# A change to a kernel

A Trainium2 kernel in raw Bass. Each change is traced through the code before it is run; then its result is given, and at the end why.

## The inputs

From the reference program:

~~~python
kernel_name = 'mk_gnn_preln_d4_gnn_r8_2ea745'
~~~

The reference program's inputs, by name, type and shape:

~~~text
x: float32 [12500, 64]
src: int32 [212500]
dst: int32 [212500]
edge_attr_64: float32 [212500, 64]
edge_attr_8: float32 [212500, 8]
edge_type_8: int32 [212500]
L0_gnn_W1: float32 [128, 128]
L0_gnn_b1: float32 [128]
L0_gnn_W2: float32 [128, 128]
L0_gnn_b2: float32 [128]
L0_gnn_W3: float32 [128, 64]
L0_gnn_b3: float32 [64]
L1_gnn_edge_matrix: float32 [8, 4096]
L1_gnn_w_ih: float32 [192, 64]
L1_gnn_w_hh: float32 [192, 64]
L1_gnn_b_ih: float32 [192]
L1_gnn_b_hh: float32 [192]
L2_gnn_pp_W1: float32 [64, 64]
L2_gnn_pp_b1: float32 [64]
L2_gnn_pp_W2: float32 [64, 64]
L2_gnn_pp_b2: float32 [64]
L2_gnn_pi_W1: float32 [128, 64]
L2_gnn_pi_b1: float32 [64]
L2_gnn_pi_W2: float32 [64, 64]
L2_gnn_pi_b2: float32 [64]
L2_gnn_pi_W3: float32 [64, 512]
L2_gnn_ii_W1: float32 [64, 64]
L2_gnn_ii_b1: float32 [64]
L2_gnn_ii_W2: float32 [64, 64]
L2_gnn_ii_b2: float32 [64]
L3_gnn_W1_l: float32 [64, 128]
L3_gnn_b1: float32 [128]
L3_gnn_W1_r: float32 [64, 128]
L3_gnn_W2_l: float32 [128, 64]
L3_gnn_b2: float32 [64]
L3_gnn_W2_r: float32 [128, 64]
~~~

## The kernel

This version passes the check below. Parts that the changes do not touch are left out, as marked.

~~~python
import concourse.bass as bass
from concourse import mybir
from contextlib import ExitStack
F32 = mybir.dt.float32
I32 = mybir.dt.int32
BF16 = mybir.dt.bfloat16
ALU = mybir.AluOpType
ACT = mybir.ActivationFunctionType
AX = mybir.AxisListType
P128 = 128
D = 64
H = 128
NT = 8
NBAS = 8
CE = 512
TL = CE // P128
W = 64
RING = 8
SL = 4
RP = RING // 2
GN = 512
GB = GN // P128
# ... lines 23 to 28 stand in the diff
    NP, CH = np_nodes, chunks
    ITERS = CH // RING
    PAIRS = CH // 2
    NB = NP // P128
    NG = NP // GN
    PASSES = -(-n_nodes // W)
    SG = -(-n_nodes // SN)
    assert ITERS > WAIT_TURNS + 4 and SG <= ITERS - WAIT_TURNS + 2 and (PASSES - 1) * W >= (SG - 1) * SN
    assert CH % RING == 0 and ITERS >= 3 and NG % 2 == 0 and NP >= n_nodes + W
    ctx = ExitStack()
    with ctx:
        def sb(name, shape, dt=F32):
            return ctx.enter_context(nc.sbuf_tensor(name, shape, dt))
        def sem(name):
            return ctx.enter_context(nc.semaphore(name))
        def dram(name, shape, dt=F32):
            return nc.dram_tensor(name, shape, dt, kind="Internal").ap()
        tab_g = dram("tab_g", [NP, H])
        tab_msg = dram("tab_msg", [NP * NT, D])
        tab_u = dram("tab_u", [NP, D])
        tab_v = dram("tab_v", [NP, D])
# ... lines 50 to 55 stand in the diff
        acc = sb("acc", [D + 1, NP])
        scr = sb("scr", [P128, NB * D])
        rel = sb("rel", [P128, CH * TL])
        src_i = sb("src_i", [P128, CH * TL], I32)
        row_i = sb("row_i", [P128, CH * TL], I32)
        first_f = sb("first_f", [P128, CH])
        base_f = sb("base_f", [P128, CH])
        base_n = sb("base_n", [P128, CH])
        node_pair = sb("node_pair", [P128, PAIRS])
        node_of = sb("node_of", [P128, CH])
        base_i = sb("base_i", [1, CH], I32)
# ... lines 67 to 69 left out
        passes_i = sb("passes_i", [1, 1], I32)
# ... lines 71 to 86 left out
        def gat(e, u):
            return gat2[:, u // 2, :, half(u)] if e == 2 else gat8[:, u]
# ... lines 89 to 122 left out
        rows_out = by_block(node_mem(1152, SB * H))
# ... lines 124 to 127 left out
        w_l0n = sb("w_l0n", [P128, H])
        w_l0m = sb("w_l0m", [H, H])
        w_l0o = sb("w_l0o", [H, D + 1])
        b_l0o = sb("b_l0o", [P128, D + 1])
        w_typ = sb("w_typ", [P128, NT * D])
# ... lines 133 to 141 left out
        b_c2 = sb("b_c2", [1, 2 * D])
        bpart = sb("bpart", [3, H], BF16)
        b_ii1 = sb("b_ii1", [P128, 1])
        raw = tT[:, :, :].rearrange("p s e -> p (s e)")
        r_pp2T, r_w1aT, r_w1bT, r_w2, r_iw1 = (raw[0:D, n * D:(n + 1) * D] for n in range(5))
# ... lines 147 to 152 stand in the diff
        r_parts = [outs[0:1, 1, n * D:(n + 1) * D].bitcast(BF16) for n in range(3)]
        PW = NBAS * CH * CE // (P128 * ITERS)
        assert PW * ITERS * P128 == NBAS * CH * CE and 2 * PW <= CE
        h_flat = h[:, :, :].rearrange("p b c -> p (b c)")
# ... lines 157 to 186 left out
        gru_of = Flow("gru", staged=1, turned=2, lifted=2, formed=3, shaped=3, mixed=2, ordered=20, normed=1, settled=1,
                      stored=32)
        sum_of = Flow("sum", staged=1, formed=1, ordered=17, settled=1, stored=16)
        conv_of = Flow("conv", staged=1, turned=2, lifted=2, formed=2, shaped=2, mixed=1, settled=1, stored=16)
        out_of = Flow("out", staged=1, turned=1, settled=1, stored=16)
        act_turn = sem("act_turn")
        pool_turn = sem("pool_turn")
        sp_turn = sem("sp_turn")
        pe_turn = sem("pe_turn")
# ... lines 196 to 200 left out
        x_added = sem("x_added")
        pair_normed = sem("pair_normed")
        rows_turned = sem("rows_turned")
        rows_lifted = sem("rows_lifted")
# ... lines 205 to 210 stand in the diff
        pair_loaded = [sem(f"pair_loaded{n}") for n in range(RP)]
        idx_ready = sem("idx_ready")
        selT_built = sem("selT_built")
        sel_built = sem("sel_built")
        sel_halved = sem("sel_halved")
        sel_summed = sem("sel_summed")
        agg_done = sem("agg_done")
# ... lines 218 to 236 left out
        def done(g, it, u, back=0):
            return g + it * RING + (u + 1 + RING - back)
        def done2(g, it, u, back=0):
            return g + it * RP + (u + 1 + RP - back)
        def done2_of(n, g, it, u, step, back=0):
            return g * n + it * (RP * n) + (u * n + step + 1 + RP * n - back)
        def done_of(n, g, it, u, step, back=0):
# ... lines 244 to 248 left out
        def at(name, loop, grp, n=0, back=0):
            before = START.get(name, 0) + sum(ADDS[name][k] * NG for k in LOOPS[:LOOPS.index(loop)])
# ... lines 251 to 259 left out
        def wait_stores(eng, loop):
            for n in range(GB):
                eng.wait_ge(stored[n], stores_by(loop, n))
        AFTER = ["T1", None]
        def flow_value(flow, name, turn0, g, n=0):
            return (turn0 + g) * flow.adds[name] + (n + 1)
        def wait_flow(eng, flow, name, turn0, g, n=0):
            eng.wait_ge(flow.sems[name], flow_value(flow, name, turn0, g, n))
        def wait_free(eng, flow, turn0, g):
            eng.wait_ge(flow.sems["stored"], (turn0 + g) * flow.adds["stored"] + 16)
        def wait_flow_end(eng, turn, flow, P):
# ... lines 271 to 276 stand in the diff
            return eng.value_load(passes_i[0:1, 0:1], min_val=1, max_val=PASSES)
        def bases_of(kind, c, count=RING):
# ... lines 279 to 284 stand in the diff
            peel = max(1, -(-last // ring))
            from_turn, pieces = nodes or (ITERS, [])
            def step(it, u, which, base):
                for lag, stage in which:
                    stage(it + (u - lag) // ring, (u - lag) % ring, base)
            def starts(first, steps):
                got = bases_of(kind, first * per, steps * per) if kind and steps > 0 else []
                return [got[n * per:(n + 1) * per] for n in range(max(steps, 0))] if kind else [None] * ring
            def pieces_at(it, u):
                for at_step, piece in pieces:
                    if at_step == u and (not isinstance(it, int) or it - from_turn < SG):
                        piece(it - from_turn)
            def turn(it, with_nodes):
                bases = starts(it * ring - base_lag, ring)
                for u in range(ring):
                    if with_nodes:
                        pieces_at(it, u)
                    step(it, u, stages, bases[u])
                if with_nodes:
                    pieces_at(it, ring)
# ... lines 305 to 346 left out
        FIRST_STORED = [(gru_of, w_ih[:, 0:3 * D], t["w_ih_T"]), (sum_of, w_ii2[0:D, :], t["ii_W2"]),
                        (conv_of, w_c1l[:, :], t["c1_Wl"]), (out_of, w_c2[:, D:2 * D], t["c2_Wr"])]
# ... lines 349 to 352 left out
        def _(sp):
# ... lines 354 to 359 left out
            sp.dma_start(w_l0n[D:D + 1, :], t["L0_b1"]).then_inc(loaded, 16)
            for u in range(SL):
                sp.dma_start(win[0:D, u, :], t["L0_W1"][D:2 * D, :]).then_inc(stored[u], 16)
            for flow, dst, src in FIRST_STORED:
                sp.dma_start(dst, src).then_inc(flow.sems["stored"], 16)
            sp.wait_ge(bias_split, 1)
            for a in range(3):
                sp.dma_start(bias_parts[a:a + 1, :], r_parts[a]).then_inc(bias_rt, 16)
# ... lines 368 to 373 stand in the diff
                with sp.Fori(0, NG // 2) as i:
                    for s in range(2):
                        sp.wait_ge(settled, at("settled", loop, i * 2 + s))
                        rows = outs[:, s, 0:GB * width * len(tables)].rearrange("p (k c) -> p k c", k=GB)
                        for n, table in enumerate(tables):
                            sp.dma_start(
                                table[bass.ds((i * 2 + s) * GN, GN), :].rearrange("(k p) c -> p k c", p=P128),
                                rows[:, :, n * width:(n + 1) * width]).then_inc(stored[s], 16)
            def windows(e, rows, table, width, extra, used):
                wait_stores(sp, AFTER[e])
                with sp.Fori(0, P) as p:
                    gp = sp.snap(p * CH)
                    sp.wait_ge(windowed, P * e + p + 1)
                    sp.sem_inc(sp_turn, 1)
                    with sp.Fori(0, ITERS) as it:
                        base = bases_of(mybir.EngineType.SP, it * RING)
                        for u in range(RING):
                            used(gp, it, u)
                            sp.sem_inc(sp_turn, 1)
                            for dst, src in extra:
                                sp.dma_start(dst[:, u % SL, :], src[:, bass.ds((it * RING + u) * CE, CE)]) \
                                  .then_inc(win_loaded[u], 16)
                            sp.dma_start(mov[rows, u % SL, :].bitcast(I32),
                                         t["dst_row"][:, bass.ds((it * RING + u) * CE, CE)].to_broadcast([D, CE])) \
                              .then_inc(win_loaded[u], 16)
                            sp.dma_start(win[rows, u % SL, 0:width], table[bass.ds(base[u], W), :]) \
                              .then_inc(win_loaded[u], 16)
            def used0(g, it, u):
                sp.wait_ge(mm1_done, done(g, it, u, SL))
            store_groups("T0", [tab_g], H)
            windows(0, slice(D, P128), tab_g, H, [(mov[0:D], t["ea64_T"])], used0)
            for j in range(NG):
                for k in range(GB):
                    rows = slice((j * GB + k) * (P128 * NT), (j * GB + k + 1) * (P128 * NT))
                    sp.wait_ge(msg_settled, j * GB + k + 1)
                    sp.dma_start(tab_msg[rows, :].rearrange("(p t) c -> p (t c)", t=NT), outs[:, k, :]) \
                      .then_inc(stored[k], 16)
            def store_rows(flow, g, turn0, tables, tile_):
                wait_flow(sp, flow, "settled", turn0, g)
                sp.sem_inc(sp_turn, 1)
# ... lines 414 to 425 stand in the diff
            with sp.Fori(0, P) as p:
                g = sp.snap(p * PAIRS)
                sp.wait_ge(windowed, P * 2 + p + 1)
                sp.sem_inc(sp_turn, 1)
                turn0 = sp.snap(p * SG)
                def load_turn(it, with_nodes):
                    base = bases_of(mybir.EngineType.SP, it * RING)
                    for u in range(RP):
                        sp.wait_ge(inter_done, done2(g, it, u, RP))
                        sp.sem_inc(sp_turn, 1)
                        sp.wait_ge(bas_spread, done2_of(NBAS, g, it, u, NBAS - 1, NBAS * RP))
                        sp.sem_inc(sp_turn, 1)
                        for s in range(2):
                            n = it * RING + (u * 2 + s)
                            rows = slice(s * D, (s + 1) * D)
                            sp.dma_start(mov[rows, u, :].bitcast(I32),
                                         t["dst_row"][:, bass.ds(n * CE, CE)].to_broadcast([D, CE])) \
                              .then_inc(pair_loaded[u], 16)
                            sp.dma_start(win[rows, u, rows], tab_v[bass.ds(base[u * 2 + s], W), :]) \
                              .then_inc(pair_loaded[u], 16)
                            sp.dma_start(bas[s * 3 * NBAS:(s + 1) * 3 * NBAS, u, :], parts[:, bass.ds(n * CE, CE)]) \
                              .then_inc(pair_loaded[u], 16)
                        if with_nodes and u == 1:
                            store_rows(sum_of, it - (WAIT_TURNS + 3), turn0, [tab_h], h_rows)
                with sp.Fori(0, WAIT_TURNS + 3) as it:
                    load_turn(it, False)
                with sp.Fori(WAIT_TURNS + 3, ITERS) as it:
# ... lines 453 to 460 stand in the diff
            made = [0]
            def const(ins):
                made[0] += 1
                ins.then_inc(consts, 1)
# ... lines 465 to 476 left out
            const(nc.gpsimd.iota(base_n[:, :].rearrange("p (t u) -> p t u", u=RING), pattern=[[SN, ITERS], [0, RING]],
                                 base=-(WAIT_TURNS - 1) * SN, channel_multiplier=0,
# ... lines 479 to 494 left out
            pool.sem_inc(sel_halved, RING)
            pool.sem_inc(sel_summed, RING)
            P = passes_of(pool)
            pool.wait_ge(normed, 5)
            nc.gpsimd.tensor_tensor(x[:, :, :], x[:, :, :], h[:, :, :], ALU.add).then_inc(residual, 1)
            with pool.Fori(0, P) as p:
                g = pool.snap(p * CH)
                first = pool.snap(p * ITERS)
                def load_piece(it):
                    pool.dma_start(piece, t["ea8_T"][:, bass.ds(it * PW, PW)]).then_inc(piece_in, 16)
                def split_piece(it):
                    pool.wait_ge(piece_in, (first + it) * 16 + 16)
                    pool.sem_inc(pool_turn, 1)
                    nc.gpsimd.tensor_copy(piece_parts[0], piece).then_inc(piece_order, 1)
                    pool.wait_ge(piece_order, (first + it) * 4 + 1)
                    nc.gpsimd.tensor_tensor(piece, piece, piece_parts[0], ALU.subtract).then_inc(piece_order, 1)
                    pool.wait_ge(piece_order, (first + it) * 4 + 2)
                    pool.sem_inc(pool_turn, 1)
                    nc.gpsimd.tensor_copy(piece_parts[1], piece).then_inc(piece_order, 1)
                    pool.wait_ge(piece_order, (first + it) * 4 + 3)
                    nc.gpsimd.tensor_tensor(piece_parts[2], piece, piece_parts[1], ALU.subtract).then_inc(piece_order, 1)
                    pool.wait_ge(piece_order, (first + it) * 4 + 4)
                    pool.sem_inc(pool_turn, 1)
# ... lines 518 to 520 left out
                def halve(it, u, _):
                    pool.wait_ge(sel_built, done(g, it, u))
                    pool.wait_ge(sel_summed, done(g, it, u, 2))
                    nc.gpsimd.tensor_tensor(sel_half[:, u % 2], sel(0, u)[:, 0:2, :], sel(0, u)[:, 2:4, :], ALU.add) \
                        .then_inc(sel_halved, 1)
                def add_up(it, u, _):
                    pool.wait_ge(sel_halved, done(g, it, u))
                    pool.wait_ge(agg_done, done(g, it, u, SL))
                    nc.gpsimd.tensor_tensor(sel_sum[:, u % SL, :], sel_half[:, u % 2, 0, :], sel_half[:, u % 2, 1, :],
                                            ALU.add).then_inc(sel_summed, 1)
                with pool.Fori(0, ITERS) as it:
                    load_piece(it)
                    for u in range(RING):
                        if u == RING // 2:
# ... lines 535 to 537 left out
                    pool.wait_ge(parts_out, (first + it) * 48 + 48)
                    pool.sem_inc(pool_turn, 1)
            def gather(e, table):
                with pool.Fori(0, P) as p:
                    g = pool.snap((P * GATHER[e] + p) * CH)
                    ga = pool.snap((P * e + p) * CH)
                    gi = pool.snap(p * PAIRS)
                    def stage(it, u, _):
                        pool.wait_ge(idx_ready, done(g, it, u))
                        if e != 2:
                            pool.wait_ge(agg_done, done(ga, it, u, RING))
                        elif u % 2 == 0:
# ... lines 550 to 555 stand in the diff
                            ).then_inc(gathered[u], 16)
                    chunk_loop(pool, [(0, stage)])
            pool.wait_ge(sums_turned, NG)
            nc.gpsimd.memset(acc[0:D, :], 0.0).then_inc(cleared, 1)
            wait_stores(pool, None)
            gather(1, tab_msg)
            wait_flow_end(pool, pool_turn, gru_of, P)
            gather(2, tab_u)
            wait_flow_end(pool, pool_turn, sum_of, P)
            gather(3, tab_h)
            wait_flow_end(pool, pool_turn, conv_of, P)
            gather(4, tab_q)
        @block.vector
        def _(dve):
            for s_, n in ((settled, START["settled"]), (idx_ready, RING), (selT_built, RING), (sel_built, RING),
                          (agg_added, RING), (hid1_ready, RING), (clipped2, RING),
                          (hid2_ready, RING), (z_done, NBAS * RP)):
                dve.sem_inc(s_, n)
# ... lines 574 to 608 left out
            P = passes_of(dve)
# ... lines 610 to 638 left out
            def set_windows(e, p):
# ... lines 640 to 650 left out
                if e == 2:
                    for s in range(2):
                        rows = slice(s * D, (s + 1) * D)
# ... lines 654 to 669 left out
                dve.sem_inc(windowed, 1)
            def edge_phase(e, make, pieces=None):
# ... lines 672 to 675 left out
                else:
                    dve.wait_ge(acc_cleared, P * ((e - 1) * SG))
                    dve.sem_inc(dve_turn, 1)
                    wait_flow_end(dve, dve_turn, [gru_of, sum_of, conv_of][e - 2], P)
# ... lines 680 to 682 left out
                with dve.Fori(0, P) as p:
                    set_windows(e, p)
                    turns = WAIT_TURNS + (2 if e == 2 else 1)
                    chunk_loop(dve, make(p), mybir.EngineType.DVE, ADD_LAG[e], per=2 if e == 2 else 1,
                               nodes=(turns, pieces(p)) if pieces else None)
                    if pieces:
                        dve.wait_ge(acc_cleared, P * ((e - 1) * SG) + p * SG + SG)
                        dve.sem_inc(dve_turn, 1)
            ADD_LAG = {0: 8, 1: 7, 2: 7, 3: 7, 4: 7}
            def add_stage(e, p, rows, banks):
                ga = dve.snap((P * e + p) * CH)
                def stage(it, u, base):
                    dve.wait_ge(agg_done, done(ga, it, u))
                    dve.wait_ge(agg_added, done(ga, it, u, 1))
# ... lines 697 to 700 left out
            def sel_stage(e, p):
                ga = dve.snap((P * e + p) * CH)
                def stage(it, u, _):
                    dve.wait_ge(agg_done, done(ga, it, u, depth(e)))
                    at_ = rel[:, bass.ds((it * RING + u) * TL, TL)]
# ... lines 706 to 717 left out
            def idx_stage(e, p, numbers):
                g = dve.snap((P * e + p) * CH)
                def stage(it, u, _):
                    dve.wait_ge(agg_done, done(g, it, u, RING))
# ... lines 722 to 724 left out
            def edge_mlp(p):
                g = dve.snap(p * CH)
                def soft(ready, softened, used, clip_src, soft_buf, hid_buf, bank0):
                    def stage(it, u, _):
                        dve.wait_ge(softened, done_of(2, g, it, u, 1))
                        dve.wait_ge(used, done(g, it, u, 2))
# ... lines 731 to 733 left out
                def clip(made, ready, clipped, soft_buf, bank0):
                    def stage(it, u, _):
                        dve.wait_ge(made, done(g, it, u))
                        dve.wait_ge(ready, done(g, it, u, 2))
# ... lines 738 to 740 left out
                def soft_of_size(it, u, _):
                    dve.wait_ge(softened1, done_of(2, g, it, u, 1))
                    dve.wait_ge(mm2_done, done(g, it, u, 2))
# ... lines 744 to 752 left out
            def interaction(p):
                g = dve.snap(p * PAIRS)
                ga = dve.snap((P * 2 + p) * CH)
# ... lines 756 to 766 left out
                def sel_pair(it, u, _):
                    dve.wait_ge(agg_done, done(ga, it, 2 * u + 1, SL))
                    for s in range(2):
                        at_ = rel[:, bass.ds((it * RING + (2 * u + s)) * TL, TL)]
# ... lines 771 to 782 left out
                def add_pair(it, u, base):
                    dve.wait_ge(agg_done, done(ga, it, 2 * u + 1))
                    for s in range(2):
                        dve.wait_ge(agg_added, done(ga, it, 2 * u + s, 1))
# ... lines 787 to 819 left out
            def norm_pair(i):
                blocks_i = slice(i * 2 * GB, (i + 1) * 2 * GB)
                rows, to = x[:, blocks_i, :], h[:, blocks_i, :]
# ... lines 823 to 843 left out
            dve.wait_ge(parts_out, P * (48 * ITERS))
            dve.sem_inc(dve_turn, 1)
# ... lines 846 to 855 left out
            def norm_group(flow, turn0, g, first, to, squares):
                ordered = flow.sems["ordered"]
                n = [first]
                def after(ins):
                    ins.then_inc(ordered, 1)
                    dve.wait_ge(ordered, flow_value(flow, "ordered", turn0, g, n[0]))
                    n[0] += 1
                rows = x[:, bass.ds(g * SB, SB), :]
                small = [P128, SB, D]
                dve.sem_inc(dve_turn, 1)
# ... lines 866 to 884 left out
            def gru_pieces(p):
# ... lines 886 to 895 left out
                def update(g):
# ... lines 897 to 904 left out
                    rows = x[:, bass.ds(g * SB, SB), :]
# ... lines 906 to 909 left out
                def rows_uv(g):
                    wait_flow(dve, f, "formed", t0_, g, 2)
                    wait_free(dve, f, t0_, g)
                    nc.vector.tensor_copy(rows_out, by_block(bank(3)[:, SN:SN + SB * H])).then_inc(f.sems["settled"], 1)
                return [(2, candidate), (3, update), (7, rows_uv)]
            def sum_pieces(p):
                t0_ = turn_base(2, p)
                f = sum_of
                def result(g):
                    wait_flow(dve, f, "formed", t0_, g)
                    clear_sums(2, t0_, g)
                    rows = x[:, bass.ds(g * SB, SB), :]
# ... lines 922 to 925 left out
                def norm3(g):
                    norm_group(f, t0_, g, 1, h[:, bass.ds(g * SB, SB), :], square2).then_inc(f.sems["settled"], 1)
                return [(2, result), (3, norm3)]
            def conv_pieces(p):
# ... lines 930 to 940 left out
                def rows_q(g):
# ... lines 942 to 944 left out
                    rows = x[:, bass.ds(g * SB, SB), :]
# ... lines 946 to 967 left out
        def _(act):
            for s_, n in ((softened1, 2 * RING), (softened2, 2 * RING), (sized1, RING), (hid_moved, RING), (inter_moved, RP),
                          (tanh_done, RP), (tan_ready, RP)):
                act.sem_inc(s_, n)
            P = passes_of(act)
# ... lines 973 to 985 left out
            def stage(loop):
                def step(j, s):
                    n = ADDS["settled"][loop] - 1
                    act.wait_ge(settled, at("settled", loop, j, n, back=2))
                    act.sem_inc(act_turn, 1)
                    nc.scalar.activation(stage_h[:, s], h[:, bass.ds(j * GB, GB), :], ACT.Copy).then_inc(staged, 1)
# ... lines 992 to 1001 left out
            with act.Fori(0, P) as p:
                g = act.snap(p * CH)
                def soften(clipped, softened, buf):
                    def stage_(it, u, _):
                        act.wait_ge(clipped, done(g, it, u))
# ... lines 1007 to 1010 left out
                def soften_size(it, u, _):
                    act.wait_ge(mm1_done, done(g, it, u))
                    act.wait_ge(hid1_ready, done(g, it, u, 2))
                    nc.scalar.activation(soft1[:, u % 2, :], bank(u % 2), ACT.Abs).then_inc(sized1, 1)
                    act.wait_ge(sized1, done(g, it, u))
# ... lines 1016 to 1019 left out
                def move(it, u, _):
                    act.wait_ge(hid_summed, done(g, it, u))
                    act.wait_ge(agg_done, done(g, it, u, 2))
# ... lines 1023 to 1037 left out
            def sums_whole(e, p):
                return act.snap((P * e + p) * CH)
            def take_sums(flow, ga, turn0, g, rows, to, with_h):
                chunks = g * RING + WAIT_TURNS * RING if not isinstance(g, int) or (g + WAIT_TURNS) * RING < CH else CH
                act.wait_ge(agg_added, ga + (chunks + RING))
                act.sem_inc(act_turn, 1)
                if with_h:
                    nc.scalar.activation(own_h, h[:, bass.ds(g * SB, SB), :], ACT.Copy)
                nc.scalar.activation(to[0:rows, :], acc[0:rows, bass.ds(g * SN, SN)], ACT.Copy) \
                    .then_inc(flow.sems["staged"], 1)
# ... lines 1048 to 1088 stand in the diff
                ga = act.snap((P * 2 + p) * CH)
                def move_inter(it, u, _):
                    act.wait_ge(inter_done, done2(g, it, u))
                    act.wait_ge(z_done, done2_of(NBAS, g, it, u, NBAS - 1, 2 * NBAS))
                    for s in range(2):
# ... lines 1094 to 1101 left out
                def move_tan(it, u, _):
                    act.wait_ge(tan_turned, done2(g, it, u))
                    act.wait_ge(agg_done, done(ga, it, 2 * u + 1, 4))
                    nc.scalar.activation(tan[:, u % 2], bank(5).rearrange("p (k c) -> p k c", k=TL), ACT.Copy) \
                        .then_inc(tan_ready, 1)
                turn0 = act.snap(p * SG)
# ... lines 1108 to 1118 stand in the diff
                          (inter_done, RP), (bas_spread, NBAS * RP), (weighed, NBAS * RP), (tan_turned, RP)):
                pe.sem_inc(s_, n)
            mm = nc.tensor.matmul
            pe.wait_ge(loaded, ALL_LOADED)
            pe.wait_ge(consts, N_CONSTS)
# ... lines 1124 to 1135 left out
            for flow, _, _ in FIRST_STORED:
                pe.wait_ge(flow.sems["stored"], 16)
            P = passes_of(pe)
# ... lines 1139 to 1143 left out
            def turn_h(loop):
                def step(j, s):
                    pe.wait_ge(staged, at("staged", loop, j))
                    pe.sem_inc(pe_turn, 1)
# ... lines 1148 to 1151 left out
            def sum_stage(e, p, width, values, n_values, banks, summed=agg_done):
                ga = pe.snap((P * e + p) * CH)
                def stage(it, u, _):
                    n_values(it, u)
                    pe.wait_ge(sel_built, done(ga, it, u))
                    if summed is agg_done:
                        pe.wait_ge(agg_added, done(ga, it, u, len(banks)))
# ... lines 1159 to 1170 left out
            with pe.Fori(0, P) as p:
                g = pe.snap(p * CH)
                def hid2_here(it, u):
                    pe.wait_ge(hid2_ready, done(g, it, u))
                def mm2(it, u, _):
                    pe.wait_ge(hid1_ready, done(g, it, u))
                    pe.wait_ge(hid2_ready, done(g, it, u, 2))
                    out_ = bank(2 + u % 2).rearrange("p (k c) -> p k c", k=TL)
                    mm(out_, ones_b[:, :], bpart[:, :].unsqueeze(1).to_broadcast([3, TL, H]), start=True, stop=False)
                    for k in range(TL):
                        last = mm(out_[:, k, :], hid1[:, u % 2, k * P128:(k + 1) * P128], w_l0m[:, :],
                                  start=False, stop=k == TL - 1)
                    last.then_inc(mm2_done, 1)
                def mm1(it, u, _):
                    pe.wait_ge(selT_built, done(g, it, u))
                    pe.wait_ge(hid1_ready, done(g, it, u, 2))
                    mm(bank(u % 2), win[:, u % SL, :], mov[:, u % SL, :], start=True, stop=True).then_inc(mm1_done, 1)
                def to_acc(it, u, _):
                    pe.wait_ge(hid_moved, done(g, it, u))
                    pe.wait_ge(agg_added, done(g, it, u, 2))
                    out_ = bank(6 + u % 2)[0:D + 1, 0:W]
                    pe.wait_ge(sel_summed, done(g, it, u))
                    mm(out_, b_l0o[:, :], sel_sum[:, u % SL, :], start=True, stop=False)
                    mm(out_, w_l0o[:, :], moved[:, u % 2, :], start=False, stop=True).then_inc(agg_done, 1)
                chunk_loop(pe, [
                    (1, mm1), (3, mm2), (6, to_acc),
# ... lines 1197 to 1204 stand in the diff
                               nodes=(WAIT_TURNS, pieces(pe.snap(p * SG))))
            def turn_sums(j):
                if j >= 2:
                    pe.wait_ge(x_added, j - 1)
# ... lines 1209 to 1228 left out
            pe.wait_ge(agg_added, P * CH + RING)
            pe.sem_inc(pe_turn, 1)
# ... lines 1231 to 1240 left out
            def gru_pieces(turn0):
                f = gru_of
                def turn_own(g):
                    wait_flow(pe, f, "staged", turn0, g)
                    pe.sem_inc(pe_turn, 1)
# ... lines 1246 to 1256 left out
                def turn_next(g):
                    wait_flow(pe, f, "normed", turn0, g)
                    pe.sem_inc(pe_turn, 1)
# ... lines 1260 to 1274 left out
            with pe.Fori(0, P) as p:
                g = pe.snap(p * PAIRS)
                gs = pe.snap(p * PAIRS + P * CH)
                ga = pe.snap((P * 2 + p) * CH)
                turn0 = pe.snap(p * SG)
                here = gathered_here(2, p)
                def inter_stage(it, u, _):
                    pe.wait_ge(selT_built, gs + it * RP + (u + 1 + RING))
# ... lines 1283 to 1303 left out
                def turn_tan(it, u, _):
                    pe.wait_ge(tanh_done, done2(g, it, u))
                    pe.sem_inc(pe_turn, 1)
                    pe.wait_ge(tan_ready, done2(g, it, u, 1))
                    pe.sem_inc(pe_turn, 1)
# ... lines 1309 to 1312 left out
                def sum_pair(it, u, _):
                    pe.wait_ge(tan_ready, done2(g, it, u))
                    pe.wait_ge(sel_built, done(ga, it, 2 * u + 1))
                    pe.wait_ge(agg_added, done(ga, it, 2 * u + 1, 2))
# ... lines 1317 to 1319 left out
                    last.then_inc(agg_done, 2)
                def result2(g):
                    wait_flow(pe, sum_of, "staged", turn0, g)
# ... lines 1323 to 1325 left out
                    last.then_inc(sum_of.sems["formed"], 1)
                chunk_loop(pe, [
# ... lines 1328 to 1330 left out
                    (3, spread(0)), (3, spread(1)), (4, weigh(6)), (4, weigh(7)), (6, sum_pair)], per=2,
                           nodes=(WAIT_TURNS + 2, [(1, result2)]))
            def conv_pieces(turn0):
                f = conv_of
                def turn_own(g):
                    wait_flow(pe, f, "staged", turn0, g)
                    pe.sem_inc(pe_turn, 1)
# ... lines 1338 to 1348 left out
                def turn_hid(g):
                    wait_flow(pe, f, "shaped", turn0, g, 1)
                    pe.sem_inc(pe_turn, 1)
# ... lines 1352 to 1363 left out
            def out_pieces(turn0):
                def turn_sum(g):
                    wait_flow(pe, out_of, "staged", turn0, g)
                    pe.sem_inc(pe_turn, 1)
# ... lines 1368 to 1370 left out
                    last.then_inc(out_of.sems["turned"], 1)
                return [(1, turn_sum)]
            plain(4, out_pieces)
def lay_out(i, RNG=RING):
# ... lines 1375 to 1388 left out
    def col(v):
        return np.ascontiguousarray(v.reshape(-1, 1))
    src, dst, typ = pad(a["src"], 0), pad(a["dst"], -1), pad(a["edge_type_8"], 0)
    first = np.concatenate([a["dst"][::CE], np.zeros(chunks - len(a["dst"][::CE]), a["dst"].dtype)])
    g = dict(
        x=np.concatenate([a["x"], np.zeros((npn - n, D), a["x"].dtype)]),
        src_em=edge_major(src), dst_em=edge_major(dst), typ_em=edge_major(typ),
# ... lines 1396 to 1425 left out
~~~

## The check

Each version is built for the chip and then run in the instruction-level simulator with its race detector on. The run must end, and the outputs must be finite and agree with the reference within bounds. A version can fail by a data race, a semaphore race, a deadlock, NaN or inf, wrong values, a read of memory that it has not written, or a refusal by the build. The simulator fills memory that was never written with NaN and refuses most reads of bytes that still belong to an earlier tile.

## Change 1, to the kernel above

~~~diff
--- before.py
+++ after.py
@@ -23,6 +23,10 @@
 SN = 256
 SB = SN // P128
 WAIT_TURNS = 5
+FETCHED = (RING - 1, TL - 1)
+SP_ROWS = 64
+FR = 8
+ACT_ROWS = P128 - SP_ROWS
 EPS = 1e-5
 CLIP = 40.0
 def build_gnn(nc, t, out, n_nodes, chunks, np_nodes):
@@ -50,6 +54,7 @@
         tab_h = dram("tab_h", [NP, D])
         tab_q = dram("tab_q", [NP, D])
         basis_parts = dram("basis_parts", [3, NBAS * CH * CE], BF16)
+        row_numbers_em = dram("row_numbers_em", [P128, CH * TL], I32)
         bias_parts = dram("bias_parts", [3, H], BF16)
         x = sb("x_nodes", [P128, NB, D])
         h = sb("h_nodes", [P128, NB, D])
@@ -147,6 +152,8 @@
         r_pp2b, r_pib1 = raw[0:D, 5 * D:5 * D + 1], raw[0:D, 5 * D + 1:5 * D + 2]
         r_wab = raw[0:D, 6 * D:8 * D]
         r_pib2 = raw[0:1, 8 * D:9 * D]
+        sp_list = w_l0m[0:1, 0:SP_ROWS].bitcast(I32)
+        act_list = w_l0n[0:1, 0:ACT_ROWS].bitcast(I32)
         r_b, r_bd = raw[0:1, 9 * D:11 * D], raw[0:1, 12 * D:14 * D]
         r_w3 = outs[0:D, 0, :]
         b_rz = outs[0:D + 1, 2, 0:2 * D]
@@ -205,6 +212,11 @@
         msg_formed = sem("msg_formed")
         msg_settled = sem("msg_settled")
         settled = sem("settled")
+        rows_kept = sem("rows_kept")
+        sp_listed = sem("sp_listed")
+        act_listed = sem("act_listed")
+        sp_fetched = sem("sp_fetched")
+        act_fetched = sem("act_fetched")
         stored = [sem(f"stored{n}") for n in range(GB)]
         win_loaded = [sem(f"win_loaded{n}") for n in range(RING)]
         gathered = [sem(f"gathered{n}") for n in range(RING)]
@@ -271,6 +283,7 @@
             eng.wait_ge(flow.sems["stored"], P * (SG * flow.adds["stored"]) + 16)
             eng.sem_inc(turn, 1)
         GATHER = {1: 0, 2: 1, 3: 2, 4: 3}
+        FETCH = {1: 0, 3: 1, 4: 2}
         WINDOW = {0: 0, 2: 1}
         def passes_of(eng):
             eng.wait_ge(counted, 1)
@@ -279,6 +292,26 @@
             return nc.values_load_multi_w_load_instructions(
                 base_i[0:1, bass.ds(c, count)], engines=[kind], min_val=0, max_val=NP - W,
                 skip_runtime_bounds_check_because="the starts are clamped when they are computed")[1]
+        def fetched_here(e, u, k):
+            return e in FETCH and (u, k) == FETCHED
+        def gathered_by(P, e, p, it, u):
+            per = {n: sum(not fetched_here(n, u, k) for k in range(TL)) for n in GATHER}
+            whole = sum(per[n] for n in GATHER if GATHER[n] < GATHER[e])
+            return P * (16 * ITERS * whole) + p * (16 * ITERS * per[e]) + it * (16 * per[e]) + 16 * per[e]
+        def list_rows(eng, e, it, first, count, to, listed):
+            u, k = FETCHED
+            numbers = row_numbers_em if e == 1 else t["src_em"]
+            col = it * (RING * TL) + (u * TL + k)
+            eng.dma_start(to, numbers[first:first + count, bass.ds(col, 1)].rearrange("p a -> a p")).then_inc(listed, 16)
+        def row_numbers(kind, e, numbers, part):
+            return nc.values_load_multi_w_load_instructions(
+                numbers[:, part * FR:(part + 1) * FR], engines=[kind], min_val=0, max_val=(NP * NT if e == 1 else NP) - 1,
+                skip_runtime_bounds_check_because="the lists hold numbers of nodes and of edge types")[1]
+        def fetch_rows(eng, e, table, first, part, rows, rows_in):
+            u, k = FETCHED
+            for n in range(FR):
+                at_ = first + part * FR + n
+                eng.dma_start(gat(e, u)[at_:at_ + 1, k, :], table[bass.ds(rows[n], 1), :]).then_inc(rows_in, 16)
         def chunk_loop(eng, stages, kind=None, base_lag=0, per=1, nodes=None):
             ring = RING // per
             last = max(lag for lag, _ in stages)
@@ -368,6 +401,7 @@
             sp.wait_ge(bias_rt, 48)
             sp.dma_start(bpart[:, :], bias_parts[:, :]).then_inc(bias_rt, 16)
             P = passes_of(sp)
+            sp.dma_start(row_numbers_em, row_i[:, :]).then_inc(rows_kept, 16)
             def h_rows(g):
                 return h[:, bass.ds(g * SB, SB), :]
             def store_groups(loop, tables, width):
@@ -414,12 +448,35 @@
                 for n, table in enumerate(tables):
                     sp.dma_start(table[bass.ds(g * SN, SN), :].rearrange("(k p) c -> p k c", p=P128),
                                  tile_(g)[:, :, n * D:(n + 1) * D]).then_inc(flow.sems["stored"], 16)
-            def store_flow(flow, tables):
+            def fetch_and_store(e, table, flow, tables, behind):
                 with sp.Fori(0, P) as p:
                     turn0 = sp.snap(p * SG)
-                    with sp.Fori(0, SG) as g:
-                        store_rows(flow, g, turn0, tables, lambda g: rows_out)
-            store_flow(gru_of, [tab_u, tab_v])
+                    ga = sp.snap((P * e + p) * CH)
+                    listed = sp.snap((P * FETCH[e] + p) * ITERS)
+                    def turn(it, with_store, last=False):
+                        sp.wait_ge(sp_listed, (listed + it) * 16 + 16)
+                        sp.sem_inc(sp_turn, 1)
+                        for part in range(SP_ROWS // FR):
+                            rows = row_numbers(mybir.EngineType.SP, e, sp_list, part)
+                            if part == 0:
+                                sp.wait_ge(agg_done, done(ga, it, FETCHED[0], RING))
+                                sp.sem_inc(sp_turn, 1)
+                            if part == SP_ROWS // FR - 1 and not last:
+                                list_rows(sp, e, it + 1, 0, SP_ROWS, sp_list, sp_listed)
+                            fetch_rows(sp, e, table, 0, part, rows, sp_fetched)
+                            if with_store and part == 3:
+                                store_rows(flow, it - behind, turn0, tables, lambda g: rows_out)
+                    list_rows(sp, e, 0, 0, SP_ROWS, sp_list, sp_listed)
+                    with sp.Fori(0, behind) as it:
+                        turn(it, False)
+                    with sp.Fori(behind, ITERS - 1) as it:
+                        turn(it, True)
+                    turn(ITERS - 1, True, True)
+                    for n in range(ITERS - behind, SG):
+                        store_rows(flow, n, turn0, tables, lambda g: rows_out)
+            wait_stores(sp, None)
+            sp.wait_ge(rows_kept, 16)
+            fetch_and_store(1, tab_msg, gru_of, [tab_u, tab_v], WAIT_TURNS + 1)
             sp.wait_ge(parts_out, P * (48 * ITERS))
             parts = basis_parts.rearrange("a (b e) -> (a b) e", b=NBAS)
             wait_flow_end(sp, sp_turn, gru_of, P)
@@ -453,8 +510,10 @@
                     load_turn(it, True)
                 for n in range(ITERS - (WAIT_TURNS + 3), SG):
                     store_rows(sum_of, n, turn0, [tab_h], h_rows)
-            store_flow(conv_of, [tab_q])
-            store_flow(out_of, [out])
+            wait_flow_end(sp, sp_turn, sum_of, P)
+            fetch_and_store(3, tab_h, conv_of, [tab_q], WAIT_TURNS + 1)
+            wait_flow_end(sp, sp_turn, conv_of, P)
+            fetch_and_store(4, tab_q, out_of, [out], WAIT_TURNS)
             wait_flow_end(sp, sp_turn, out_of, P)
         @block.gpsimd
         def _(pool):
@@ -550,6 +609,8 @@
                             pool.wait_ge(inter_done, done2(gi, it, u // 2, RP))
                         pool.sem_inc(pool_turn, 1)
                         for k in range(TL):
+                            if fetched_here(e, u, k):
+                                continue
                             nc.gpsimd.indirect_dma_start(
                                 out=gat(e, u)[:, k, :], out_offset=None, in_=table,
                                 in_offset=bass.IndirectOffsetOnAxis(ap=idx[:, u, k:k + 1], axis=0),
@@ -1048,41 +1109,78 @@
             def taken(flow, name, turn0, g):
                 wait_flow(act, flow, name, turn0, g)
                 act.sem_inc(act_turn, 1)
-            def groups(e, chain):
+            def fetch_and_groups(e, table, chain):
                 with act.Fori(0, P) as p:
                     ga = sums_whole(e, p)
                     turn0 = act.snap(p * SG)
-                    whole = ITERS - WAIT_TURNS + 1
-                    with act.Fori(0, min(SG, whole)) as g:
-                        chain(ga, turn0, g)
-                    for g in range(whole, SG):
-                        chain(ga, turn0, g)
-            def gru_chain(ga, turn0, g):
+                    listed = act.snap((P * FETCH[e] + p) * ITERS)
+                    def rows_of(it, last=False):
+                        def rows(part):
+                            if part == 0:
+                                act.wait_ge(act_listed, (listed + it) * 16 + 16)
+                                act.sem_inc(act_turn, 1)
+                            rows_ = row_numbers(mybir.EngineType.Activation, e, act_list, part)
+                            if part == 0:
+                                act.wait_ge(agg_done, done(ga, it, FETCHED[0], RING))
+                                act.sem_inc(act_turn, 1)
+                            if part == ACT_ROWS // FR - 1 and not last:
+                                list_rows(act, e, it + 1, SP_ROWS, ACT_ROWS, act_list, act_listed)
+                            fetch_rows(act, e, table, SP_ROWS, part, rows_, act_fetched)
+                        return rows
+                    list_rows(act, e, 0, SP_ROWS, ACT_ROWS, act_list, act_listed)
+                    with act.Fori(0, WAIT_TURNS) as it:
+                        rows = rows_of(it)
+                        for part in range(ACT_ROWS // FR):
+                            rows(part)
+                    with act.Fori(WAIT_TURNS, ITERS - 1) as it:
+                        chain(ga, turn0, it - WAIT_TURNS, rows_of(it))
+                    chain(ga, turn0, ITERS - 1 - WAIT_TURNS, rows_of(ITERS - 1, True))
+                    for g in range(ITERS - WAIT_TURNS, SG):
+                        chain(ga, turn0, g, lambda part: None)
+            def gru_chain(ga, turn0, g, rows):
                 f = gru_of
+                rows(0)
                 take_sums(f, ga, turn0, g, D, own_sum, True)
                 wait_flow(act, f, "turned", turn0, g)
                 nc.scalar.activation(hT[0:D, 0, 0:SN], bank(0)[0:D, 0:SN], ACT.Copy).then_inc(f.sems["lifted"], 1)
+                rows(1)
                 wait_flow(act, f, "formed", turn0, g)
                 nc.scalar.activation(gates, by_block(bank(1))[:, :, 0:2 * D], ACT.Sigmoid).then_inc(f.sems["shaped"], 1)
+                rows(2)
                 wait_flow(act, f, "mixed", turn0, g, 1)
                 nc.scalar.activation(cand, cand, ACT.Tanh).then_inc(f.sems["shaped"], 1)
+                rows(3)
+                rows(4)
+                rows(5)
                 wait_flow(act, f, "turned", turn0, g, 1)
                 nc.scalar.activation(hT[0:D, 1, 0:SN], bank(2)[0:D, 0:SN], ACT.Copy).then_inc(f.sems["lifted"], 1)
+                rows(6)
                 wait_flow(act, f, "formed", turn0, g, 1)
                 nc.scalar.activation(tT[0:D, 0, 0:SN], bank(3)[0:D, 0:SN], ACT.Tanh).then_inc(f.sems["shaped"], 1)
-            def conv_chain(ga, turn0, g):
+                rows(7)
+            def conv_chain(ga, turn0, g, rows):
                 f = conv_of
+                rows(0)
                 take_sums(f, ga, turn0, g, D, own_sum, True)
                 wait_flow(act, f, "turned", turn0, g)
                 nc.scalar.activation(hT[0:D, 0, 0:SN], bank(0)[0:D, 0:SN], ACT.Copy).then_inc(f.sems["lifted"], 1)
+                rows(1)
                 wait_flow(act, f, "formed", turn0, g)
                 nc.scalar.activation(self_part, by_block(bank(1)[:, SB * H:2 * SB * H]), ACT.Copy) \
                     .then_inc(f.sems["shaped"], 1)
+                rows(2)
                 wait_flow(act, f, "mixed", turn0, g)
                 nc.scalar.activation(hidn, hidn, ACT.Relu).then_inc(f.sems["shaped"], 1)
+                rows(3)
+                rows(4)
+                rows(5)
                 wait_flow(act, f, "turned", turn0, g, 1)
                 nc.scalar.activation(tT[:, 0, 0:SN], bank(2)[:, 0:SN], ACT.Copy).then_inc(f.sems["lifted"], 1)
-            groups(1, gru_chain)
+                rows(6)
+                rows(7)
+            wait_stores(act, None)
+            act.wait_ge(rows_kept, 16)
+            fetch_and_groups(1, tab_msg, gru_chain)
             act.preload_act_table_set("exp_and_others")
             with act.Fori(0, P) as p:
                 g = act.snap(p * PAIRS)
@@ -1108,11 +1206,18 @@
                 chunk_loop(act, [(3, move_inter), (5, move_tan), (4, tanh_ii)], per=2,
                            nodes=(WAIT_TURNS + 2, [(0, lambda g: take_sums(sum_of, ga, turn0, g, D + 1, sum2, False)),
                                                    (3, lambda g: taken(sum_of, "ordered", turn0, g))]))
-            groups(3, conv_chain)
-            def out_chain(ga, turn0, g):
+            wait_flow_end(act, act_turn, sum_of, P)
+            fetch_and_groups(3, tab_h, conv_chain)
+            def out_chain(ga, turn0, g, rows):
+                rows(0)
                 take_sums(out_of, ga, turn0, g, D, own_sum, False)
+                for part in range(1, 5):
+                    rows(part)
                 taken(out_of, "settled", turn0, g)
-            groups(4, out_chain)
+                for part in range(5, ACT_ROWS // FR):
+                    rows(part)
+            wait_flow_end(act, act_turn, conv_of, P)
+            fetch_and_groups(4, tab_q, out_chain)
         @block.tensor
         def _(pe):
             for s_, n in ((agg_done, RING), (mm1_done, RING), (mm2_done, RING), (hid_summed, RING),
@@ -1197,8 +1302,16 @@
                     (5, sum_stage(0, p, H, lambda u: hid2[:, u % 2, :].rearrange("p (k c) -> p k c", k=TL),
                                   hid2_here, (4, 5), hid_summed))])
             def gathered_here(e, p):
-                gg = pe.snap((P * GATHER[e] + p) * ITERS)
-                return lambda it, u: pe.wait_ge(gathered[u], (gg + it) * (16 * TL) + 16 * TL)
+                fetched = pe.snap((P * FETCH[e] + p) * ITERS) if e in FETCH else None
+                def here(it, u):
+                    pe.wait_ge(gathered[u], gathered_by(P, e, p, it, u))
+                    if e in FETCH and u == FETCHED[0]:
+                        pe.sem_inc(pe_turn, 1)
+                        pe.wait_ge(sp_fetched, (fetched + it) * (16 * SP_ROWS) + 16 * SP_ROWS)
+                        pe.sem_inc(pe_turn, 1)
+                        pe.wait_ge(act_fetched, (fetched + it) * (16 * ACT_ROWS) + 16 * ACT_ROWS)
+                        pe.sem_inc(pe_turn, 1)
+                return here
             def plain(e, pieces):
                 with pe.Fori(0, P) as p:
                     chunk_loop(pe, [(0, sum_stage(e, p, D, lambda u: gat(e, u), gathered_here(e, p), range(4, 8)))],
~~~

### Trace

1. Hunks in order.
- Constants: FETCHED = (7, 3), SP_ROWS = 64, FR = 8, ACT_ROWS = 64.
- DRAM `row_numbers_em` [128, CH*4], I32.
- `sp_list` and `act_list`, I32 views of 64 words in partition 0 of `w_l0m` and `w_l0n`.
- Semaphores `rows_kept`, `sp_listed`, `act_listed`, `sp_fetched`, `act_fetched`.
- `FETCH`, and helpers for gather totals, list loads, register loads and row DMAs.
- SP: a copy of `row_i` to DRAM; fetch loops replace `store_flow` in phases 1, 3 and 4.
- Pool: skips k = 3 of u = 7.
- ACT: fetches between parts of the node chains.
- PE: new gather counts and two fetch waits.

2. Is each skipped row supplied? Pool keeps 3 gathers for u = 7 and 4 for the rest. SP writes partitions 0..63 (parts 0..7, `first + part * FR + n`) and ACT writes 64..127. `gat(e, u)[at_:at_ + 1, k, :]` is one row of D. The column is it*32 + 28 + 3 = it*32 + 31, which equals (it*RING + 7)*TL + 3, the layout used by `rel`. Phase 1 uses numbers from `row_i`, matching `(p t) c` with t = NT; phases 3 and 4 use `src_em`. Coverage is complete.

3. Gather totals for u = 7: `per` = {1: 3, 2: 4, 3: 3, 4: 3}. Phase 1, it = 0 waits 48; the next trip waits 96. Phase 2 starts from P*16*ITERS*3 and adds 64 per trip. Phase 3 starts from 7 units, phase 4 from 10. Other u use 4, 8 and 12, as before. The counts agree with the `continue` in Pool.

4. Can a fetch count be met by the wrong DMAs? Each trip adds 64*16 = 1024 to each fetch semaphore. PE waits for (fetched + it)*1024 + 1024. The next trip's DMAs come after `agg_done, done(ga, it, FETCHED[0], RING)`. For it = 1 that is ga + 16: chunk 7 of trip 0 plus the initial 8. PE summed that chunk only after both full fetch counts. The engines' completions therefore do not mix between trips. The same wait protects the slot from being overwritten while PE reads it. At it = 0 it demands all chunks of earlier phases or passes.

5. Lists: trip 0 is requested before the loop. Each trip waits (listed + it)*16 + 16. Parts 0..6 are loaded into registers and used; part 7 is loaded before `list_rows(... it + 1 ...)` overwrites the list, and its fetches use the registers. At most one list DMA is outstanding per semaphore. The last trip requests none, so the next pass starts at (FETCH*P + p)*ITERS with equal counts. The register loads precede the overwriting DMA on the same sequencer.

6. Do the list views clobber live weights? `w_l0m` is read by `mm2` in phase 0. The first list DMA on either engine follows `wait_stores(..., None)`, so the message rows exist, and those depend on the phase 0 sums through `pe.wait_ge(agg_added, P * CH + RING)`. That closes `w_l0m`. Readers of `w_l0n` are in omitted lines; its name and its bias row `L0_b1` place it in layer 0 as well. No printed later reader exists.

7. Is `row_i` ready when SP copies it? The copy follows `passes_of(sp)`, a wait on `counted`. The producer of `row_i` and the increment of `counted` are both omitted; no printed line contradicts the order. Consumers do wait for `rows_kept` on both engines, at 16.

8. Table reads: phase 1 waits for all message stores on SP and ACT. Phase 3 waits `wait_flow_end(..., sum_of, P)` before reading `tab_h`, and phase 4 waits for conv's end before `tab_q`. These totals include the initial 16, so every store has landed. The Trainium skill says a dependent DMA needs the earlier one's full count; these waits supply it. The piece buffers of phase 0 could share memory with the gathers, but DVE waits `parts_out` before the later phase, which precedes the message stores.

9. Deadlock through ACT? In turn it, ACT must issue all eight parts before PE can sum (it, 7), yet its chain g = it - 5 waits on DVE pieces that run in DVE turn g + 6 = it + 1. For gru, `candidate` is at step 2 there. With sel depth 4, DVE has by then needed agg_done up to (it, 4); `update` at step 3 needs (it, 5). Neither needs (it, 7). Adding at lag 7 reaches (it, 3) at step 2, harmless too. So `mixed` arrives before rows(3..5).

10. Rows 6 and 7 come after `turned` 1 and `formed` 1. PE's `turn_next` waits `normed`, and its step is omitted. At step 7 of PE turn it, PE has summed (it, 6), DVE can finish update, and both values arrive before chunk 7 is attempted. At step 8 it would be a cycle. The printed lines do not settle the step; `pieces_at(it, ring)` makes 8 possible. Conv's `turned` 1 has the same dependence. `depth(e)` is omitted as well; a larger value only loosens the DVE side.

11. ACT in phase 4 waits `settled` after part 4. An early DVE piece (2 or 3) is safe, while step 5 or later at depth 4 would need (it, 7). The piece list is omitted. SP uses `behind` = 5 for this flow but 6 for gru and conv, whose rows come out late (`rows_uv` at step 7), which fits an early output piece.

12. SP in phase 1: part 3 of turn it stores g = it - 6, settled at DVE (it, 7), which even at depth 4 would need agg_done only up to (it, 1). PE reaches chunk 1 without the fetch, so no cycle. Stores for g = ITERS - 6 up to SG - 1 follow the loop. `wait_free` in DVE for g needs g - 1's store, made in SP turn g + 5, also earlier.

13. Trip ends: the chain runs g = 0..ITERS - 6 unconditionally, then ITERS - 5..SG - 1, so SG must be at least ITERS - 5. The old `min(SG, whole)` is gone. However `pieces_at` has no SG test for a register `it`, so PE turns starting at 5 already run such g in their dynamic trips; the exact end of that loop is omitted. `take_sums` with integer g = ITERS - 6 waits (ITERS - 1)*8 chunks, correct before chunk 7 of the last turn.

14. Operand legality: SP and ACT may issue HWDGE DMAs; rows are 256 B in the same dtype, SBUF partition in dim 0. The list source has a strided last dim, 64 short descriptors, slow but far below 65,535. The fetch semaphores reach 3*P*ITERS*1024, and this stays a risk.

15. Weighing: slot reuse, counts, lists and tables all close on printed waits. The open points are the omitted PE and DVE piece steps, where an unfavourable step would hang. The riskiest new access is the row DMA into `gat(e, 7)[:, 3, :]`, closed by `agg_done, done(ga, it, FETCHED[0], RING)` and PE's two fetch waits. The forecast is a pass, with a deadlock as the main alternative.

Verdict before the run: it passes the check (chance of passing: 67 in 100).

### Result

The version was refused by the build.

~~~text
ValueError: Your last dimension for row_numbers_em ap.ap=[[1664, 64]] isn't contiguous! This results in O(n) DMAs for 1 element each. Fix or silence with `dma_start(..., allow_slow_non_contiguous=True)` or `with nc.allow_non_contiguous_dma(reason=...)`, which add [1, 1] padding
  line 385, in build_gnn: @block.sync
  line 479, in _: fetch_and_store(1, tab_msg, gru_of, [tab_u, tab_v], WAIT_TURNS + 1)
  line 469, in fetch_and_store: list_rows(sp, e, 0, 0, SP_ROWS, sp_list, sp_listed)
  line 305, in list_rows: eng.dma_start(to, numbers[first:first + count, bass.ds(col, 1)].rearrange("p a -> a p")).then_inc(listed, 16)
~~~

## Trying a fix

The build refuses the source of the DMA in `list_rows`. The change takes one column of `row_numbers_em`, `[P128, CH * TL]`, with `.rearrange("p a -> a p")`: 64 words that lie 1664 elements apart, hence `ap.ap=[[1664, 64]]`, a last dimension that is not contiguous. Step 14 saw the stride but called it only slow. Phases 3 and 4 take the same column of `t["src_em"]`, so they carry the same slip. A repair has to give each trip's numbers in consecutive DRAM words. Only column 31 of each 32 is read, so `row_i` and `src_i` can each be stored one `[128, 1]` column at a time, their partitions becoming 128 adjacent words. Transposing in the list load itself cannot do this, because its source words stay 1664 elements apart. That `src_i` holds the numbers of `src_em` is likely, its load being left out.

~~~diff
--- before.py
+++ after.py
@@ -55,5 +55,5 @@
         tab_q = dram("tab_q", [NP, D])
         basis_parts = dram("basis_parts", [3, NBAS * CH * CE], BF16)
-        row_numbers_em = dram("row_numbers_em", [P128, CH * TL], I32)
+        row_lists = dram("row_lists", [2 * ITERS * P128, 1], I32)
         bias_parts = dram("bias_parts", [3, H], BF16)
         x = sb("x_nodes", [P128, NB, D])
@@ -300,8 +300,6 @@
             return P * (16 * ITERS * whole) + p * (16 * ITERS * per[e]) + it * (16 * per[e]) + 16 * per[e]
         def list_rows(eng, e, it, first, count, to, listed):
-            u, k = FETCHED
-            numbers = row_numbers_em if e == 1 else t["src_em"]
-            col = it * (RING * TL) + (u * TL + k)
-            eng.dma_start(to, numbers[first:first + count, bass.ds(col, 1)].rearrange("p a -> a p")).then_inc(listed, 16)
+            at_ = it * P128 + ((0 if e == 1 else ITERS * P128) + first)
+            eng.dma_start(to, row_lists[bass.ds(at_, count), :].rearrange("p a -> a p")).then_inc(listed, 16)
         def row_numbers(kind, e, numbers, part):
             return nc.values_load_multi_w_load_instructions(
@@ -402,5 +400,4 @@
             sp.dma_start(bpart[:, :], bias_parts[:, :]).then_inc(bias_rt, 16)
             P = passes_of(sp)
-            sp.dma_start(row_numbers_em, row_i[:, :]).then_inc(rows_kept, 16)
             def h_rows(g):
                 return h[:, bass.ds(g * SB, SB), :]
@@ -476,5 +473,10 @@
                         store_rows(flow, n, turn0, tables, lambda g: rows_out)
             wait_stores(sp, None)
-            sp.wait_ge(rows_kept, 16)
+            with sp.Fori(0, ITERS) as it:
+                for n, numbers in enumerate((row_i, src_i)):
+                    col = it * (RING * TL) + (FETCHED[0] * TL + FETCHED[1])
+                    sp.dma_start(row_lists[bass.ds(it * P128 + n * ITERS * P128, P128), :],
+                                 numbers[:, bass.ds(col, 1)]).then_inc(rows_kept, 16)
+            sp.wait_ge(rows_kept, 32 * ITERS)
             fetch_and_store(1, tab_msg, gru_of, [tab_u, tab_v], WAIT_TURNS + 1)
             sp.wait_ge(parts_out, P * (48 * ITERS))
@@ -1180,5 +1182,5 @@
                 rows(7)
             wait_stores(act, None)
-            act.wait_ge(rows_kept, 16)
+            act.wait_ge(rows_kept, 32 * ITERS)
             fetch_and_groups(1, tab_msg, gru_chain)
             act.preload_act_table_set("exp_and_others")
~~~

Every list load now reads 64 adjacent words, and each column store writes 128 adjacent words from one element per partition. The two stores per trip raise `rows_kept` to `32 * ITERS`, which SP and ACT both await. They come after the message stores, when both sources should be complete. The refusal should go, but it hid everything behind it: the register loads, fetch semaphores that grow by 1024 per trip, and the unseen piece steps. A second fault is about as likely as a pass. Chance of passing: 50 in 100.

The patched version passed the check.

The run confirms that adjacent list words remove the refusal and that the outputs agree, though the patched version was not run on a chip. The patch cures the fault for the check. "has to give" overstates: the message also offers an opt-out. That `src_i` matches `src_em`, and that `src_i` and `row_i` are complete when the column stores read them, were guesses at left-out lines, which the outputs support. Given up is the early copy: 2 * ITERS column stores, still one word per partition, now follow the message stores.

## Why change 1 failed

The rule comes from the message: in a raw Bass kernel such as this one, the builder refuses a DMA whose last dimension is not contiguous unless the call, or an `nc.allow_non_contiguous_dma` block around it, opts out. The rearrange `"p a -> a p"` puts the strided dimension last, and the printed pattern shows that dimension alone, without the one of size one. Before the change these lines had no such DMA: Pool fetched every gathered row through `idx` in SBUF, and `list_rows` with its column load did not exist.

On a chip. The build refuses this version, so no program exists and nothing reaches a chip.

The trace in hindsight. Step 14 went wrong. It wrote that "The list source has a strided last dim, 64 short descriptors, slow but far below 65,535", so it had the deciding fact and tested it only against the HWDGE descriptor limit. It assumed that slow meant accepted, although the printed call carries no opt-out. The Trainium skill's DMA rules warn that a strided last dim lowers to one descriptor per element; the refusal itself is the builder's, known from the message. Step 15 overstated as well: it wrote that lists and tables "all close on printed waits" and named only the piece steps as open, although the list load is what the build refuses, and steps 6 and 7 had left the readers of `w_l0n` and the producer of `row_i` to omitted lines.

The waits of steps 3 and 4 hold when recounted: `done(ga, 1, 7, RING)` is ga + 16, each trip adds 1024 per fetch semaphore, and phases 2, 3 and 4 start from 3, 7 and 10 gather units. Steps 10 and 11 left a possible hang open; the patched version keeps the order of the fetches and the node chains and passed, so no hang showed in that run. Step 14's other risk, fetch semaphores reaching 3*P*ITERS*1024, stands in the patched version too and stopped nothing in its check.

To carry over. When a change adds a DMA with a sliced or rearranged access pattern, such as one column across the rows of a DRAM table, write out the step of the last dimension on its DRAM side, leaving out those of size one; if it is more than 1, look for the builder's opt-out on that call or around it, or for a layout that makes that dimension contiguous, before judging descriptor counts.
